# A change to a kernel

A Trainium2 kernel in raw Bass. Each change is traced through the code before it is run; then its result is given, and at the end why.

## The inputs

From the reference program:

~~~python
kernel_name = 'mk_xattn_ffn_d1_seqx_r8_160c64'
~~~

The reference program's inputs, by name, type and shape:

~~~text
x: float32 [4, 256, 256]
ctx_1024: float32 [4, 256, 128]
L0_xattn_Wq: float32 [128, 128]
L0_xattn_bq: float32 [128]
L0_xattn_Wk: float32 [128, 128]
L0_xattn_bk: float32 [128]
L0_ffn_gate_w: float32 [8, 256]
L0_ffn_w_gate: float32 [8, 128, 256]
L0_ffn_w_up: float32 [8, 128, 256]
L0_ffn_w_down: float32 [8, 256, 128]
L0_ffn_sh_gate: float32 [256, 256]
L0_ffn_sh_up: float32 [256, 256]
L0_ffn_sh_down: float32 [256, 256]
L0_ffn_se_gate_w: float32 [1, 256]
~~~

## The kernel

This version passes the check below. Parts that the changes do not touch are left out, as marked.

~~~python
from contextlib import ExitStack
import numpy as np
import concourse.bass as bass
from concourse import mybir
P = 128
B = 4
L = 256
D = 128
E = 8
LT = L // P
KT = L // P
HB = 2
HT = HB * LT
N = HB * L
UNITS = E + 2
R = E + 2
WU = 3 * KT * P
EPS = 1e-5
WARM = 8
SPLIT0 = 4
SLOTS = 4
ROWS = 32
RSQRT_SEED = float(0x5F1FFFF9)
RSQRT_STEPS = 9
RSQRT_A, RSQRT_B = 0.703952253, 2.38924456
# ... lines 26 to 29 left out
ALU = mybir.AluOpType
ACT = mybir.ActivationFunctionType
AX = mybir.AxisListType
def xattn_moe_kernel(nc, proj, x, router, ffn, out):
    with ExitStack() as ctx:
        def sb(name, shape, dt=F32):
            return ctx.enter_context(nc.sbuf_tensor(name, shape, dt))
        def sem(name):
            return ctx.enter_context(nc.semaphore(name))
        bank = [ctx.enter_context(nc.psum_tensor(f"bank{i}", [P, 512], F32)) for i in range(8)]
        gate_ps, comb_ps = bank[0], bank[2]
        acc_ps = bank[3:5]
# ... lines 42 to 46 left out
        ffn_hi = sb("ffn_hi", [P, UNITS, WU], F32R)
        ffn_lo = sb("ffn_lo", [P, UNITS, WU], F32R)
# ... lines 49 to 63 left out
        xcT = sb("xcT", [P, HB, KT, L])
        xcT_hi = sb("xcT_hi", [P, HB, KT, L], F32R)
        xcT_lo = sb("xcT_lo", [P, HB, KT, L], F32R)
# ... lines 67 to 70 left out
        probT_hi = sb("probT_hi", [P, HB, KT, L], F32R)
        probT_lo = sb("probT_lo", [P, HB, KT, L], F32R)
# ... lines 73 to 77 left out
        x1T = sb("x1T", [P, KT, B * L])
# ... lines 79 to 95 left out
        weighted = sb("weighted", [P, N])
        act_sb = sb("act_sb", [P, N])
        act_hi = sb("act_hi", [P, 2, N], F32R)
        act_lo = sb("act_lo", [P, 2, N], F32R)
# ... lines 100 to 108 left out
        warm_ready, mean_ready = sem("warm_ready"), sem("mean_ready")
        qk_ready, q_stored, k_stored = sem("qk_ready"), sem("q_stored"), sem("k_stored")
        xc_ready = [sem(f"xc_ready{b}") for b in range(B)]
        xcT_ready, xcT_hi_ready = sem("xcT_ready"), sem("xcT_hi_ready")
        energy_ready, nmax_ready, exp_ready = sem("energy_ready"), sem("nmax_ready"), sem("exp_ready")
        prob_ready, probT_ready, probT_hi_ready = sem("prob_ready"), sem("probT_ready"), sem("probT_hi_ready")
        xcT_stored = sem("xcT_stored")
        xcT_lo_ready, probT_lo_ready, nmean_ready = sem("xcT_lo_ready"), sem("probT_lo_ready"), sem("nmean_ready")
        xm_ready, x1_ready = sem("xm_ready"), sem("x1_ready")
        mean2_ready, x1c_ready, rsqrt_step = sem("mean2_ready"), sem("x1c_ready"), sem("rsqrt_step")
        xn_ready = [sem("xn_ready0"), sem("xn_ready1")]
        xnT_ready, xnT_hi_ready, xnT_lo_ready = sem("xnT_ready"), sem("xnT_hi_ready"), sem("xnT_lo_ready")
        x1T_ready, x1T_stored = sem("x1T_ready"), sem("x1T_stored")
        score_ready, margin_ready, tanh_ready = sem("score_ready"), sem("margin_ready"), sem("tanh_ready")
        comb_ready, combT_ready, combT_stored = sem("comb_ready"), sem("combT_ready"), sem("combT_stored")
        rows_stored = sem("rows_stored")
        comb_in = [sem(f"comb_in{e}") for e in range(E + 1)]
        cb_ready, gate_ready, up_ready, down_ready = (sem("cb_ready"), sem("gate_ready"), sem("up_ready"),
                                                      sem("down_ready"))
        sums_ready = sem("sums_ready")
        silu_ready, weighted_ready, act_ready = sem("silu_ready"), sem("weighted_ready"), sem("act_ready")
        act_hi_ready, act_lo_ready = sem("act_hi_ready"), sem("act_lo_ready")
        out_ready, out_stored = sem("out_ready"), sem("out_stored")
# ... lines 132 to 136 left out
        Q_BANK = [bank[3], bank[0], bank[3]]
        K_BANK = [bank[4], bank[2], bank[4]]
        UP_BANK = [bank[1], bank[7]] + [bank[2 - g % 2] for g in range(2, 2 * UNITS)]
        E_BANK = [bank[6], bank[1], bank[3], bank[4]]
        XCT_BANK = [bank[5], bank[0], bank[7], bank[5]]
        PT_BANK = [bank[7], bank[2], bank[4], bank[5]]
        XM_BANK = [bank[5], bank[0], bank[5], bank[6]]
        XNT_BANK = [bank[6], bank[1], bank[7], bank[5]]
        X1T_BANK = [bank[7], bank[2], bank[6], bank[7]]
        SCORE_BANK = [bank[5], bank[5]]
        COMBT_BANK = [bank[6], bank[6]]
        PIECES = [[(0, 0, N), (1, 0, N)], [(0, 0, N), (1, 0, L), (1, L, N)]]
        CTX = [(0, L), (L, N), (N, B * L)]
        def rsqrt_steps(norm, h, n):
            return (2 * h + norm - 1) * RSQRT_STEPS + n
        def tiles(ps):
            return ps[:, :].rearrange("p (t n) -> p t n", t=2)
        def scores_of(h):
            return SCORE_BANK[h][:, 0:HT * 2 * R].rearrange("p (t r) -> p t r", t=HT)
        def w_of(w, g, kind, k):
            c = (kind * KT + k) * P
            return w[:, g % UNITS, c:c + P]
        block = ctx.enter_context(nc.Block())
        @block.sync
        def _(sp):
            for i, (c0, c1) in enumerate(((0, C0 + L), (C0 + L, C0 + N), (C0 + N, C0 + B * L))):
                if i == 2:
                    sp.dma_start(router_sb[:], router).then_inc(router_in, 16)
                sp.dma_start(proj_sb[:, c0:c1], proj[:, c0:c1]).then_inc(proj_in[i], 16)
            for u in range(UNITS):
                if u >= SLOTS:
                    sp.wait_ge(ffn_split, u - SLOTS + 1)
                sp.dma_start(ffn_sb[:, u % SLOTS, :], ffn[u]).then_inc(ffn_in[u], 16)
                if u == SLOTS + 1:
                    sp.wait_ge(rows_stored, 1)
                    for e in range(1, E + 1):
                        sp.dma_start(comb_all[:, e, :], comb_rows[ROWS + e:ROWS + e + 1, 0:1, :]
                                     .broadcast_to([1, P, N])).then_inc(comb_in[e], 16)
            sp.wait_ge(rows_stored, 2)
            for e in range(E + 1):
                sp.wait_ge(weighted_ready, e + 1 if e < E else UNITS)
                sp.dma_start(comb_all[:, e, :], comb_rows[ROWS + e:ROWS + e + 1, 1:2, :]
                             .broadcast_to([1, P, N])).then_inc(comb_in[e], 16)
            done = 0
            for h in range(2):
                for k, c0, c1 in PIECES[h]:
                    done += 1
                    sp.wait_ge(out_ready, done)
                    sp.dma_start(out[k, :, h * N + c0:h * N + c1],
                                 x1T[:, k, h * N + c0:h * N + c1]).then_inc(out_stored, 16)
            sp.wait_ge(out_stored, 16 * done)
        @block.gpsimd
        def _(pool):
            def center(b):
                pool.wait_ge(mean_ready, b + 1)
                for i in range(b * LT, (b + 1) * LT):
                    last = pool.tensor_scalar(xc[:, i, :], x_sb[:, i, :], mv[:, i, 0:1], None, ALU.subtract)
                last.then_inc(xc_ready[b], 1)
            def store_xcT_lo(b):
                pool.wait_ge(xcT_stored, b + 1)
                pool.tensor_tensor(xcT_lo[:, b % HB], xcT[:, b % HB], xcT_hi[:, b % HB].bitcast(F32),
                                   ALU.subtract).then_inc(xcT_lo_ready, 1)
            def demean(b):
                pool.wait_ge(mean2_ready, b + 1)
                for i in range(b * LT, (b + 1) * LT):
                    last = pool.tensor_scalar(xn[:, i, :], x1[:, i, :], mv2[:, i, 0:1], None, ALU.subtract)
                last.then_inc(x1c_ready, 1)
            pool.memset(zeros[:], 0.0).then_inc(pool_step, 1)
            pool.wait_ge(pool_step, 1)
            pool.affine_select(out=ident[:], in_=zeros[:], compare_op=ALU.not_equal, fill=1.0, base=0,
                               pattern=[[-1, P]], channel_multiplier=1)
            pool.iota(iota8[:], pattern=[[0, HT], [1, E]], base=0, channel_multiplier=0,
                      allow_small_or_imprecise_dtypes=True).then_inc(const_ready, 1)
            pool.memset(select[:].bitcast(F32), 0.0)
            pool.memset(comb_parts[:].bitcast(F32), 0.0).then_inc(pool_step, 1)
            pool.wait_ge(pool_step, 2)
            for base in (0, -(E + 1)):
                pool.affine_select(out=select[:], in_=select[:], compare_op=ALU.not_equal, fill=1.0, base=base,
                                   pattern=[[0, P]], channel_multiplier=1).then_inc(pool_step, 1)
                pool.wait_ge(pool_step, 3 if base == 0 else 4)
            center(0)
            center(1)
            store_xcT_lo(0)
            pool.wait_ge(router_in, 16)
            pool.tensor_copy(router_parts[:, :, 0], router_sb[:]).then_inc(pool_step, 1)
            pool.wait_ge(pool_step, 5)
            pool.tensor_tensor(router_parts[:, :, 1], router_sb[:], router_parts[:, :, 0].bitcast(F32),
                               ALU.subtract).then_inc(router_split, 1)
            center(2)
            store_xcT_lo(1)
            demean(0)
            for u in range(UNITS):
                pool.wait_ge(ffn_hi_ready, u + 1)
                pool.tensor_tensor(ffn_lo[:, u, :], ffn_sb[:, u % SLOTS, :], ffn_hi[:, u, :].bitcast(F32),
                                   ALU.subtract).then_inc(ffn_split, 1)
                if u == 0:
                    store_xcT_lo(2)
                    store_xcT_lo(3)
                elif u == 6:
                    demean(2)
        @block.scalar
        def _(act):
# ... lines 239 to 241 left out
            def store(dst, bias, i, ps, stored, which):
                cols = slice(*CTX[i])
                act.wait_ge(qk_ready, 2 * i + which + 1)
                act.activation(dst[:, cols], ps[:, 0:CTX[i][1] - CTX[i][0]], ACT.Identity,
                               bias=bias).then_inc(stored, 1)
            def store_q(i):
                store(qT, bq, i, Q_BANK[i], q_stored, 0)
            def store_k(i):
                store(kT, bk, i, K_BANK[i], k_stored, 1)
            def split_hi(u):
                act.wait_ge(ffn_in[u], 16)
                act.copy(ffn_hi[:, u, :], ffn_sb[:, u % SLOTS, :]).then_inc(ffn_hi_ready, 1)
            def store_xcT(b):
                act.wait_ge(xcT_ready, b + 1)
                if b >= HB:
                    act.wait_ge(xm_ready, b - HB + 1)
                act.copy(xcT_hi[:, b % HB], tiles(XCT_BANK[b])).then_inc(xcT_hi_ready, 1)
            def store_plain_xcT(b):
                act.wait_ge(xcT_ready, b + 1)
                if b >= HB:
                    act.wait_ge(xcT_lo_ready, b - HB + 1)
                act.copy(xcT[:, b % HB], tiles(XCT_BANK[b])).then_inc(xcT_stored, 1)
            def load_table(func):
                act.activation(unread[:], unread_in[:], func)
            def exps(b):
                act.wait_ge(nmax_ready, b + 1)
                for t in range(LT):
                    i = b * LT + t
                    last = act.activation(pexp[:, b, t, :], tiles(E_BANK[b])[:, t, :], ACT.Exp,
                                          bias=nmax[:, i:i + 1], accum_out=psums[:, i:i + 1])
                last.then_inc(exp_ready, 1)
            def store_probT(b):
                act.wait_ge(probT_ready, b + 1)
                act.copy(probT_hi[:, b % HB], tiles(PT_BANK[b])).then_inc(probT_hi_ready, 1)
            def center(b):
                act.wait_ge(nmean_ready, 1)
                for t in range(LT):
                    last = act.activation(xc[:, b * LT + t, :], x_sb[:, b * LT + t, :], ACT.Identity,
                                          bias=nmean[:, t:t + 1])
                last.then_inc(xc_ready[b], 1)
            def scale_xn(b):
                act.wait_ge(x1c_ready, b // HB + 1)
                act.wait_ge(rsqrt_step, rsqrt_steps(2, b // HB, RSQRT_STEPS))
                for i in range(b * LT, (b + 1) * LT):
                    last = act.activation(xn[:, i, :], xn[:, i, :], ACT.Copy, scale=rstd2[:, i:i + 1])
                last.then_inc(xn_ready[0], 1)
            def store_xnT_hi(b):
                act.wait_ge(xnT_ready, b + 1)
                act.copy(xnT_hi[:, :, b * L:(b + 1) * L], tiles(XNT_BANK[b])).then_inc(xnT_hi_ready, 1)
            def store_x1T(b):
                act.wait_ge(x1T_ready, b + 1)
                act.copy(x1T[:, :, b * L:(b + 1) * L], tiles(X1T_BANK[b])).then_inc(x1T_stored, 1)
            def routing_tanh(h):
                act.wait_ge(margin_ready, h + 1)
                act.activation(tanh_sb[:], margin[:], ACT.Tanh, scale=0.5).then_inc(tanh_ready, 1)
            def store_combT(h):
                act.wait_ge(combT_ready, h + 1)
                act.copy(combT[:], COMBT_BANK[h][:, :]).then_inc(combT_stored, 1)
            def store_rows(h):
                act.wait_ge(combT_ready, h + 1)
                rows = slice(ROWS, ROWS + E + 1)
                act.copy(comb_rows[rows, h, :], COMBT_BANK[h][rows, :]).then_inc(rows_stored, 1)
            act.wait_ge(warm_ready, 1)
            load_table(ACT.Exp)
# ... lines 306 to 308 left out
            store_xcT(0)
            store_plain_xcT(0)
            exps(0)
            exps(1)
            store_probT(0)
            store_xcT(1)
            store_probT(1)
            store_plain_xcT(1)
            store_q(2)
            store_k(2)
            split_hi(0)
            center(3)
            split_hi(1)
            for b in (2, 3):
                store_xcT(b)
                store_plain_xcT(b)
            scale_xn(0)
            for b in range(HB):
                store_xnT_hi(b)
            for b in range(HB, B):
                exps(b)
            split_hi(2)
            load_table(ACT.Silu)
            between = {0: [(store_x1T, 0), (store_x1T, 1), (routing_tanh, 0), (store_probT, 2), (store_probT, 3),
                           (store_combT, 0), (store_rows, 0),
                           (split_hi, 3)],
                       4: [(scale_xn, 2)],
                       5: [(store_xnT_hi, 2), (store_xnT_hi, 3), (store_x1T, 2)],
                       6: [(store_x1T, 3), (routing_tanh, 1)], 8: [(store_rows, 1)]}
            for g in range(2 * UNITS):
                act.wait_ge(gate_ready, g + 1)
                if g >= 2:
                    act.wait_ge(weighted_ready, g - 1)
                act.activation(silu_sb[:, g % 2, :], gate_ps[:, :], ACT.Silu).then_inc(silu_ready, 1)
                if g == 0:
                    for step, i in between[0]:
                        step(i)
                act.wait_ge(act_ready, g + 1)
                if g >= 2:
                    act.wait_ge(down_ready, g - 1)
                act.copy(act_hi[:, g % 2, :], act_sb[:]).then_inc(act_hi_ready, 1)
                if g:
                    for step, i in between.get(g, []):
                        step(i)
                if SPLIT0 + g < UNITS:
                    split_hi(SPLIT0 + g)
        @block.vector
        def _(dve):
            count = [0]
            def then(ins):
                count[0] += 1
                ins.then_inc(dve_step, 1)
                dve.wait_ge(dve_step, count[0])
            def rsqrt(norm, h, first=0, last=RSQRT_STEPS):
                n0, n1 = h * HT, (h + 1) * HT
                var = (mv, mv2)[norm - 1][:, n0:n1, 1]
                y = (rstd, rstd2)[norm - 1][:, n0:n1]
                v, s, t = veps[:, n0:n1], seed[:, n0:n1], yy[:, n0:n1]
                for n in range(first, last):
                    if n == 0:
                        dve.wait_ge((mean_ready, mean2_ready)[norm - 1], (h + 1) * HB)
                    else:
                        dve.wait_ge(rsqrt_step, rsqrt_steps(norm, h, n))
                    a, c = ((-RSQRT_A, RSQRT_A * RSQRT_B), (-0.5, 1.5))[n // 3 == 2]
                    if n == 0:
                        step = dve.tensor_scalar(v, var, EPS, None, ALU.add)
                    elif n == 1:
                        step = dve.tensor_scalar(s, v.bitcast(I32), 1, None, ALU.logical_shift_right)
                    elif n == 2:
                        step = dve.tensor_scalar(y.bitcast(I32), s, -1.0, RSQRT_SEED, ALU.mult, ALU.add)
                    elif n % 3 == 0:
                        step = dve.scalar_tensor_tensor(t, y, a, y, ALU.mult, ALU.mult)
                    elif n % 3 == 1:
                        step = dve.tensor_tensor(t, t, v, ALU.mult)
                    else:
                        step = dve.scalar_tensor_tensor(y, t, c, y, ALU.add, ALU.mult)
                    step.then_inc(rsqrt_step, 1)
            def moments(src, st, m, b):
                for i in range(b * LT, (b + 1) * LT):
                    last = dve.bn_stats(st[:, i, :], src[:, i, :])
                then(last)
                for i in range(b * LT, (b + 1) * LT):
                    last = dve.bn_aggr(m[:, i, :], st[:, i, :])
                return last
            def norm1_moments(b):
                dve.wait_ge(x_in[b], 16)
                moments(x_sb, stats, mv, b).then_inc(mean_ready, 1)
            def norm1_nmean(b):
                dve.wait_ge(mean_ready, b + 1)
                dve.tensor_scalar(nmean[:], mv[:, b * LT:(b + 1) * LT, 0], -1.0, None,
                                  ALU.mult).then_inc(nmean_ready, 1)
            def row_max(b):
                dve.wait_ge(energy_ready, b + 1)
                dve.reduce_max(nmax[:, b * LT:(b + 1) * LT], tiles(E_BANK[b]), AX.X,
                               negate=True).then_inc(nmax_ready, 1)
            def normalise(b):
                dve.wait_ge(exp_ready, b + 1)
                then(dve.reciprocal(rsum[:, b * LT:(b + 1) * LT], psums[:, b * LT:(b + 1) * LT]))
                for t in range(LT):
                    i = b * LT + t
                    last = dve.tensor_scalar(pexp[:, b, t, :], pexp[:, b, t, :], rsum[:, i:i + 1], None, ALU.mult)
                last.then_inc(prob_ready, 1)
            def store_probT_lo(b):
                dve.wait_ge(probT_hi_ready, b + 1)
                dve.tensor_tensor(probT_lo[:, b % HB], tiles(PT_BANK[b]), probT_hi[:, b % HB].bitcast(F32),
                                  ALU.subtract).then_inc(probT_lo_ready, 1)
            def add_attention(b):
                dve.wait_ge(rsqrt_step, rsqrt_steps(1, b // HB, RSQRT_STEPS))
                dve.wait_ge(xm_ready, b + 1)
                for t in range(LT):
                    i = b * LT + t
                    last = dve.scalar_tensor_tensor(x1[:, i, :], tiles(XM_BANK[b])[:, t, :], rstd[:, i:i + 1],
                                                    x_sb[:, i, :], ALU.mult, ALU.add)
                last.then_inc(x1_ready, 1)
            def norm2_moments(b):
                dve.wait_ge(x1_ready, b + 1)
                moments(x1, stats2, mv2, b).then_inc(mean2_ready, 1)
            def norm2(b):
                dve.wait_ge(rsqrt_step, rsqrt_steps(2, b // HB, RSQRT_STEPS))
                for i in range(b * LT, (b + 1) * LT):
                    last = dve.tensor_scalar(xn[:, i, :], x1[:, i, :], mv2[:, i, 0:1], rstd2[:, i:i + 1],
                                             ALU.subtract, ALU.mult)
                last.then_inc(xn_ready[1], 1)
            def store_xnT_lo(b):
                dve.wait_ge(xnT_hi_ready, b + 1)
                cols = slice(b * L, (b + 1) * L)
                dve.tensor_tensor(xnT_lo[:, :, cols], tiles(XNT_BANK[b]), xnT_hi[:, :, cols].bitcast(F32),
                                  ALU.subtract).then_inc(xnT_lo_ready, 1)
            def top_two(h):
                dve.wait_ge(score_ready, h + 1)
                then(dve.tensor_reduce(score[:], scores_of(h).rearrange("p t (i r) -> p t r i", i=2), AX.X, ALU.add))
                for t in range(HT):
                    dve.max(top[:, t, :], score[:, t, 0:E])
                then(dve.tensor_copy(margin[:, :, 1], score[:, :, E]))
                dve.tensor_tensor(margin[:, :, 0], top[:, :, 0], top[:, :, 1],
                                  ALU.subtract).then_inc(margin_ready, 1)
                for t in range(HT):
                    last = dve.max_index(topi[:, t, :], top[:, t, :], score[:, t, 0:E])
                then(last)
            def combine(h):
                comb = comb_parts[:, :, ROWS:ROWS + E + 1].bitcast(F32)
                for i, pick in enumerate((pick0, pick1)):
                    last = dve.tensor_tensor(pick[:], iota8[:], topi[:, :, i:i + 1].broadcast_to([P, HT, E]),
                                             ALU.is_equal)
                then(last)
                then(dve.tensor_tensor(differ[:], pick0[:], pick1[:], ALU.subtract))
                dve.wait_ge(tanh_ready, h + 1)
                then(dve.tensor_scalar(share[:], tanh_sb[:, :, 0], 0.5, 0.5, ALU.mult, ALU.add))
                dve.tensor_scalar(comb[:, :, E], tanh_sb[:, :, 1], 0.5, 0.5, ALU.mult, ALU.add)
                then(dve.tensor_tensor(differ[:], differ[:], share[:].rearrange("p (t i) -> p t i", i=1)
                                       .broadcast_to([P, HT, E]), ALU.mult))
                last = dve.tensor_tensor(comb[:, :, 0:E], differ[:], pick1[:], ALU.add)
                if h == 0:
                    then(last)
                    then(dve.tensor_copy(comb_parts[:, :, 0:E + 1], comb))
                    last = dve.tensor_tensor(comb_parts[:, :, E + 1:2 * (E + 1)], comb,
                                             comb_parts[:, :, 0:E + 1].bitcast(F32), ALU.subtract)
                last.then_inc(comb_ready, 1)
            def finish(h, pieces):
                dve.wait_ge(x1T_stored, (h + 1) * HB)
                for k, c0, c1 in pieces:
                    if k == 0:
                        dve.wait_ge(sums_ready, h + 1)
                    else:
                        dve.wait_ge(down_ready, (h + 1) * UNITS)
                    rows = x1T[:, k, h * N + c0:h * N + c1]
                    dve.tensor_tensor(rows, acc_ps[k][:, c0:c1], rows, ALU.add).then_inc(out_ready, 1)
            dve.memset(unread_in[:], 0.0)
            dve.memset(warm[:], 0.0).then_inc(warm_ready, 1)
            for b in range(B):
                norm1_moments(b)
            norm1_nmean(3)
            row_max(0)
            rsqrt(1, 0, 0, 2)
            row_max(1)
            rsqrt(1, 0, 2, 3)
            normalise(0)
            rsqrt(1, 0, 3, 4)
            normalise(1)
            rsqrt(1, 0, 4, 7)
            store_probT_lo(0)
            rsqrt(1, 0, 7)
            store_probT_lo(1)
            for b in range(HB):
                add_attention(b)
                norm2_moments(b)
            rsqrt(2, 0)
            norm2(1)
            row_max(2)
# ... lines 498 to 501 left out
                normalise(b)
            dve.wait_ge(const_ready, 1)
            top_two(0)
            combine(0)
            store_probT_lo(2)
            store_probT_lo(3)
            after_act = {1: [(add_attention, 2)], 2: [(norm2_moments, 2)], 3: [(rsqrt, 2, 1, 0, 3)],
                         4: [(norm2, 3)], 7: [(combine, 1)]}
            after_lo = {0: [(rsqrt, 1, 1)], 1: [(add_attention, 3)], 2: [(norm2_moments, 3)],
                        3: [(rsqrt, 2, 1, 3)],
                        5: [(store_xnT_lo, 2), (store_xnT_lo, 3)], 6: [(top_two, 1)]}
            for g in range(2 * UNITS):
                dve.wait_ge(silu_ready, g + 1)
                if g == 0:
                    dve.wait_ge(cb_ready, 1)
                    weights = comb_ps[:, :]
                else:
                    e = min(g % UNITS, E)
                    dve.wait_ge(comb_in[e], 16 * (1 + (g >= UNITS and e > 0)))
                    weights = comb_all[:, e, :]
                dve.tensor_tensor(weighted[:], weights, silu_sb[:, g % 2, :], ALU.mult).then_inc(weighted_ready, 1)
                dve.wait_ge(weighted_ready, g + 1)
                dve.wait_ge(up_ready, g + 1)
                dve.tensor_tensor(act_sb[:], UP_BANK[g][:, :], weighted[:], ALU.mult).then_inc(act_ready, 1)
                for step, *args in after_act.get(g, []):
                    step(*args)
                dve.wait_ge(act_hi_ready, g + 1)
                dve.tensor_tensor(act_lo[:, g % 2, :], act_sb[:], act_hi[:, g % 2, :].bitcast(F32),
                                  ALU.subtract).then_inc(act_lo_ready, 1)
                for step, *args in after_lo.get(g, []):
                    step(*args)
                if g == UNITS:
                    finish(0, PIECES[0])
            finish(1, PIECES[1])
        @block.tensor
        def _(pe):
            def project(i):
                c0, c1 = CTX[i]
                pe.wait_ge(proj_in[i], 16)
                for w, ps, stored in ((wqT, Q_BANK[i], q_stored), (wkT, K_BANK[i], k_stored)):
                    if i == HB:
                        pe.wait_ge(stored, 1)
                    pe.matmul(ps[:, 0:c1 - c0], w, ctxT[:, c0:c1], start=True, stop=True).then_inc(qk_ready, 1)
            def transpose4(dst, src):
                for k in range(KT):
                    for t in range(LT):
                        last = pe.transpose(dst[:, k, t * P:(t + 1) * P], src[:, t, k * P:(k + 1) * P], ident[:])
                return last
            def energy(b):
                pe.wait_ge(q_stored, min(b, HB) + 1)
                pe.wait_ge(k_stored, min(b, HB) + 1)
                for t in range(LT):
                    n = b * L + t * P
                    last = pe.matmul(tiles(E_BANK[b])[:, t, :], qT[:, n:n + P], kT[:, b * L:(b + 1) * L],
                                     start=True, stop=True)
                last.then_inc(energy_ready, 1)
            def transpose_xc(b):
                pe.wait_ge(xc_ready[b], 1)
                transpose4(tiles(XCT_BANK[b]), xc[:, b * LT:(b + 1) * LT, :]).then_inc(xcT_ready, 1)
            def transpose_prob(b):
                pe.wait_ge(prob_ready, b + 1)
                transpose4(tiles(PT_BANK[b]), pexp[:, b]).then_inc(probT_ready, 1)
            def attend(b):
                for x_part, p_part, ready in ((xcT_hi, probT_hi, (xcT_hi_ready, probT_hi_ready)),
                                              (xcT_lo, probT_hi, (xcT_lo_ready,)),
                                              (xcT_hi, probT_lo, (probT_lo_ready,))):
                    for part in ready:
                        pe.wait_ge(part, b + 1)
                    for t in range(LT):
                        for k in range(KT):
                            last = pe.matmul(tiles(XM_BANK[b])[:, t, :], x_part[:, b % HB, k, t * P:(t + 1) * P],
                                             p_part[:, b % HB, k, :], start=(x_part is xcT_hi and p_part is
                                                                             probT_hi and t == 0 and k == 0),
                                             stop=(p_part is probT_lo and t == LT - 1 and k == KT - 1))
                last.then_inc(xm_ready, 1)
            def warm_up(n):
                for _ in range(n):
                    pe.matmul(comb_ps[:, :], warm[:, 0:P], warm[:], start=True, stop=True)
            def transpose_xn(b):
                pe.wait_ge(xn_ready[b % HB], b // HB + 1)
                transpose4(tiles(XNT_BANK[b]), xn[:, b * LT:(b + 1) * LT, :]).then_inc(xnT_ready, 1)
            def transpose_x1(b):
                transpose4(tiles(X1T_BANK[b]), x1[:, b * LT:(b + 1) * LT, :]).then_inc(x1T_ready, 1)
            def route(h):
                pe.wait_ge(router_split, 1)
                pe.wait_ge(xcT_stored, 4)
                pe.wait_ge(xnT_lo_ready, (h + 1) * HB)
                for t in range(HT):
                    cols = slice(h * N + t * P, h * N + (t + 1) * P)
                    parts = [(a, k) for k in range(KT) for a in (xnT_lo, xnT_hi)]
                    for i, (a, k) in enumerate(parts):
                        last = pe.matmul(scores_of(h)[:, t, :], a[:, k, cols],
                                         router_parts[:, k].rearrange("p i r -> p (i r)"),
                                         start=(i == 0), stop=(i == len(parts) - 1))
                last.then_inc(score_ready, 1)
            def transpose_comb(h):
                pe.wait_ge(comb_ready, h + 1)
                for t in range(HT):
                    last = pe.transpose(COMBT_BANK[h][:, t * P:(t + 1) * P], comb_parts[:, t, :].bitcast(F32),
                                        ident[:])
                last.then_inc(combT_ready, 1)
            def weights_of_tokens():
                pe.wait_ge(combT_stored, 1)
                pe.wait_ge(x1T_stored, 2)
                pe.matmul(comb_ps[:, :], select[:], combT[:], start=True, stop=True).then_inc(cb_ready, 1)
            def hidden(g, kind, ps):
                cols = slice(g // UNITS * N, (g // UNITS + 1) * N)
                pe.wait_ge(xnT_hi_ready, (g // UNITS + 1) * HB)
                parts = [(w, a, k) for w, a in ((ffn_hi, xnT_hi), (ffn_lo, xnT_hi), (ffn_hi, xnT_lo))
                         for k in range(KT)]
                for i, (w, a, k) in enumerate(parts):
                    if i == 4:
                        pe.wait_ge(xnT_lo_ready, (g // UNITS + 1) * HB)
                    last = pe.matmul(ps[:, :], w_of(w, g, kind, k), a[:, k, cols],
                                     start=(i == 0), stop=(i == len(parts) - 1))
                return last
            def down(g):
                if g == 0:
                    pe.wait_ge(exp_ready, 3)
                    pe.wait_ge(probT_lo_ready, 3)
                if g == UNITS:
                    pe.wait_ge(out_ready, len(PIECES[0]))
                for parts, ready in ((((ffn_hi, act_hi), (ffn_lo, act_hi)), act_hi_ready),
                                     (((ffn_hi, act_lo),), act_lo_ready)):
                    pe.wait_ge(ready, g + 1)
                    for k in range(KT):
                        for w, a in parts:
                            last = pe.matmul(acc_ps[k][:, :], w_of(w, g, 2, k), a[:, g % 2, :],
                                             start=(g % UNITS == 0 and w is ffn_hi and a is act_hi),
                                             stop=(g % UNITS == UNITS - 1 and a is act_lo))
                        if k == 0 and g % UNITS == UNITS - 1 and parts[0][1] is act_lo:
                            last.then_inc(sums_ready, 1)
                last.then_inc(down_ready, 1)
            def before_second(step, b):
                if (step, b) == (transpose_prob, 2):
                    pe.wait_ge(exp_ready, 4)
                elif (step, b) == (transpose_prob, 3):
                    pe.wait_ge(margin_ready, 1)
                elif (step, b) == (transpose_xc, 2):
                    pe.wait_ge(probT_lo_ready, 1)
                elif (step, b) == (transpose_xc, 3):
                    pe.wait_ge(x1_ready, 1)
                elif (step, b) == (attend, 2):
                    pe.wait_ge(probT_lo_ready, 4)
                elif (step, b) == (attend, 3):
                    pe.wait_ge(rows_stored, 1)
                elif (step, b) == (transpose_xn, 2):
                    pe.wait_ge(act_ready, 2)
                elif (step, b) == (transpose_xn, 3):
                    pe.wait_ge(x1_ready, 3)
                elif (step, b) == (transpose_x1, 2):
                    pe.wait_ge(x1_ready, 4)
                elif (step, b) == (transpose_x1, 3):
                    pe.wait_ge(xnT_lo_ready, 3)
                elif (step, b) == (transpose_comb, 1):
                    pe.wait_ge(x1T_stored, 3)
# ... lines 658 to 663 left out
            energy(0)
            energy(1)
            project(2)
            transpose_prob(0)
            transpose_xc(1)
            transpose_prob(1)
            pe.wait_ge(xcT_stored, 1)
            attend(0)
            pe.wait_ge(xcT_stored, 2)
            attend(1)
            for b in (2, 3):
                before_second(transpose_xc, b)
                transpose_xc(b)
            energy(2)
            energy(3)
            warm_up(WARM)
            transpose_xn(0)
            transpose_xn(1)
            pe.wait_ge(xcT_stored, 3)
            transpose_x1(0)
            transpose_x1(1)
            between = {1: [(attend, 2), (attend, 3)],
                       5: [(transpose_xn, 2), (transpose_xn, 3), (transpose_x1, 2)],
                       6: [(transpose_x1, 3), (route, 1)], 8: [(transpose_comb, 1)]}
            for g in range(2 * UNITS):
                if g < UNITS:
                    pe.wait_ge(ffn_split, g + 1)
                if g >= 1:
                    pe.wait_ge(silu_ready, g)
                if g == 1:
                    before_second(transpose_prob, 2)
                    transpose_prob(2)
                    before_second(transpose_prob, 3)
                    transpose_prob(3)
                hidden(g, 0, gate_ps).then_inc(gate_ready, 1)
                if g == 0:
                    route(0)
                if g == 1:
                    transpose_comb(0)
                    pe.wait_ge(x1T_stored, 1)
                elif g == 2:
                    pe.wait_ge(act_ready, 1)
                    pe.wait_ge(weighted_ready, 1)
                elif g >= 3:
                    pe.wait_ge(act_ready, g - 1)
                hidden(g, 1, UP_BANK[g]).then_inc(up_ready, 1)
                if g == 1:
                    weights_of_tokens()
# ... lines 712 to 717 left out
def kernel(x, ctx_1024, L0_xattn_Wq, L0_xattn_bq, L0_xattn_Wk, L0_xattn_bk, L0_ffn_gate_w, L0_ffn_w_gate,
# ... lines 719 to 721 left out
    def rows(a):
        return np.asarray(a, dtype=np.float32)
# ... lines 724 to 728 left out
    def hidden_blocks(experts, shared):
        w = np.concatenate([rows(experts), rows(shared).reshape(2, P, L)], axis=0)
        return w.reshape(UNITS, P, KT, P).transpose(0, 3, 2, 1).reshape(UNITS, P, KT * P)
# ... lines 732 to 737 left out
    args = [nc.dram_tensor(name, a.shape, F32, kind="ExternalInput").ap() for name, a in arrays.items()]
    out = nc.dram_tensor("out", (KT, P, B * L), F32, kind="ExternalOutput").ap()
# ... lines 740 to 743 left out
~~~

## The check

Each version is built for the chip and then run in the instruction-level simulator with its race detector on. The run must end, and the outputs must be finite and agree with the reference within bounds. A version can fail by a data race, a semaphore race, a deadlock, NaN or inf, wrong values, a read of memory that it has not written, or a refusal by the build. The simulator fills memory that was never written with NaN and refuses most reads of bytes that still belong to an earlier tile.

## Change 1, to the kernel above

~~~diff
--- before.py
+++ after.py
@@ -112,8 +112,9 @@
         xcT_ready, xcT_hi_ready = sem("xcT_ready"), sem("xcT_hi_ready")
         energy_ready, nmax_ready, exp_ready = sem("energy_ready"), sem("nmax_ready"), sem("exp_ready")
         prob_ready, probT_ready, probT_hi_ready = sem("prob_ready"), sem("probT_ready"), sem("probT_hi_ready")
-        xcT_stored = sem("xcT_stored")
-        xcT_lo_ready, probT_lo_ready, nmean_ready = sem("xcT_lo_ready"), sem("probT_lo_ready"), sem("nmean_ready")
+        xcT_stored = {b: sem(f"xcT_stored{b}") for b in (0, 2, 3)}
+        xcT_lo_ready = [sem(f"xcT_lo_ready{b}") for b in range(B)]
+        probT_lo_ready, nmean_ready = sem("probT_lo_ready"), sem("nmean_ready")
         xm_ready, x1_ready = sem("xm_ready"), sem("x1_ready")
         mean2_ready, x1c_ready, rsqrt_step = sem("mean2_ready"), sem("x1c_ready"), sem("rsqrt_step")
         xn_ready = [sem("xn_ready0"), sem("xn_ready1")]
@@ -145,7 +146,10 @@
         X1T_BANK = [bank[7], bank[2], bank[6], bank[7]]
         SCORE_BANK = [bank[5], bank[5]]
         COMBT_BANK = [bank[6], bank[6]]
-        PIECES = [[(0, 0, N), (1, 0, N)], [(0, 0, N), (1, 0, L), (1, L, N)]]
+        def columns(g):
+            return [slice(0, N)] if g < 2 * UNITS - 1 else [slice(0, L), slice(L, N)]
+        PIECES = [[(k, cols.start, cols.stop) for cols in columns((h + 1) * UNITS - 1) for k in range(KT)]
+                  for h in range(2)]
         CTX = [(0, L), (L, N), (N, B * L)]
         def rsqrt_steps(norm, h, n):
             return (2 * h + norm - 1) * RSQRT_STEPS + n
@@ -156,6 +160,12 @@
         def w_of(w, g, kind, k):
             c = (kind * KT + k) * P
             return w[:, g % UNITS, c:c + P]
+        def store_out(engine, h, pieces):
+            for i in pieces:
+                k, c0, c1 = PIECES[h][i]
+                engine.wait_ge(out_ready, h * len(PIECES[0]) + i + 1)
+                engine.dma_start(out[k, :, h * N + c0:h * N + c1],
+                                 x1T[:, k, h * N + c0:h * N + c1]).then_inc(out_stored, 16)
         block = ctx.enter_context(nc.Block())
         @block.sync
         def _(sp):
@@ -177,14 +187,9 @@
                 sp.wait_ge(weighted_ready, e + 1 if e < E else UNITS)
                 sp.dma_start(comb_all[:, e, :], comb_rows[ROWS + e:ROWS + e + 1, 1:2, :]
                              .broadcast_to([1, P, N])).then_inc(comb_in[e], 16)
-            done = 0
             for h in range(2):
-                for k, c0, c1 in PIECES[h]:
-                    done += 1
-                    sp.wait_ge(out_ready, done)
-                    sp.dma_start(out[k, :, h * N + c0:h * N + c1],
-                                 x1T[:, k, h * N + c0:h * N + c1]).then_inc(out_stored, 16)
-            sp.wait_ge(out_stored, 16 * done)
+                store_out(sp, h, range(0, len(PIECES[h]), 1 + h))
+            sp.wait_ge(out_stored, 16 * (len(PIECES[0]) + len(PIECES[1])))
         @block.gpsimd
         def _(pool):
             def center(b):
@@ -193,9 +198,9 @@
                     last = pool.tensor_scalar(xc[:, i, :], x_sb[:, i, :], mv[:, i, 0:1], None, ALU.subtract)
                 last.then_inc(xc_ready[b], 1)
             def store_xcT_lo(b):
-                pool.wait_ge(xcT_stored, b + 1)
+                pool.wait_ge(xcT_stored[b], 1)
                 pool.tensor_tensor(xcT_lo[:, b % HB], xcT[:, b % HB], xcT_hi[:, b % HB].bitcast(F32),
-                                   ALU.subtract).then_inc(xcT_lo_ready, 1)
+                                   ALU.subtract).then_inc(xcT_lo_ready[b], 1)
             def demean(b):
                 pool.wait_ge(mean2_ready, b + 1)
                 for i in range(b * LT, (b + 1) * LT):
@@ -223,7 +228,6 @@
             pool.tensor_tensor(router_parts[:, :, 1], router_sb[:], router_parts[:, :, 0].bitcast(F32),
                                ALU.subtract).then_inc(router_split, 1)
             center(2)
-            store_xcT_lo(1)
             demean(0)
             for u in range(UNITS):
                 pool.wait_ge(ffn_hi_ready, u + 1)
@@ -259,8 +263,8 @@
             def store_plain_xcT(b):
                 act.wait_ge(xcT_ready, b + 1)
                 if b >= HB:
-                    act.wait_ge(xcT_lo_ready, b - HB + 1)
-                act.copy(xcT[:, b % HB], tiles(XCT_BANK[b])).then_inc(xcT_stored, 1)
+                    act.wait_ge(xcT_lo_ready[b - HB], 1)
+                act.copy(xcT[:, b % HB], tiles(XCT_BANK[b])).then_inc(xcT_stored[b], 1)
             def load_table(func):
                 act.activation(unread[:], unread_in[:], func)
             def exps(b):
@@ -313,7 +317,6 @@
             store_probT(0)
             store_xcT(1)
             store_probT(1)
-            store_plain_xcT(1)
             store_q(2)
             store_k(2)
             split_hi(0)
@@ -327,11 +330,10 @@
                 store_xnT_hi(b)
             for b in range(HB, B):
                 exps(b)
-            split_hi(2)
             load_table(ACT.Silu)
-            between = {0: [(store_x1T, 0), (store_x1T, 1), (routing_tanh, 0), (store_probT, 2), (store_probT, 3),
+            between = {0: [(routing_tanh, 0), (store_x1T, 0), (store_x1T, 1), (store_probT, 2), (store_probT, 3),
                            (store_combT, 0), (store_rows, 0),
-                           (split_hi, 3)],
+                           (split_hi, 2), (split_hi, 3)],
                        4: [(scale_xn, 2)],
                        5: [(store_xnT_hi, 2), (store_xnT_hi, 3), (store_x1T, 2)],
                        6: [(store_x1T, 3), (routing_tanh, 1)], 8: [(store_rows, 1)]}
@@ -343,15 +345,17 @@
                 if g == 0:
                     for step, i in between[0]:
                         step(i)
-                act.wait_ge(act_ready, g + 1)
                 if g >= 2:
                     act.wait_ge(down_ready, g - 1)
-                act.copy(act_hi[:, g % 2, :], act_sb[:]).then_inc(act_hi_ready, 1)
+                for i, cols in enumerate(columns(g)):
+                    act.wait_ge(act_ready, g + 1 + i)
+                    act.copy(act_hi[:, g % 2, cols], act_sb[:, cols]).then_inc(act_hi_ready, 1)
                 if g:
                     for step, i in between.get(g, []):
                         step(i)
                 if SPLIT0 + g < UNITS:
                     split_hi(SPLIT0 + g)
+            store_out(act, 1, range(1, len(PIECES[1]), 2))
         @block.vector
         def _(dve):
             count = [0]
@@ -408,6 +412,10 @@
                     i = b * LT + t
                     last = dve.tensor_scalar(pexp[:, b, t, :], pexp[:, b, t, :], rsum[:, i:i + 1], None, ALU.mult)
                 last.then_inc(prob_ready, 1)
+            def store_xcT_lo(b):
+                dve.wait_ge(xcT_hi_ready, b + 1)
+                dve.tensor_tensor(xcT_lo[:, b % HB], tiles(XCT_BANK[b]), xcT_hi[:, b % HB].bitcast(F32),
+                                  ALU.subtract).then_inc(xcT_lo_ready[b], 1)
             def store_probT_lo(b):
                 dve.wait_ge(probT_hi_ready, b + 1)
                 dve.tensor_tensor(probT_lo[:, b % HB], tiles(PT_BANK[b]), probT_hi[:, b % HB].bitcast(F32),
@@ -466,11 +474,11 @@
                 last.then_inc(comb_ready, 1)
             def finish(h, pieces):
                 dve.wait_ge(x1T_stored, (h + 1) * HB)
-                for k, c0, c1 in pieces:
-                    if k == 0:
-                        dve.wait_ge(sums_ready, h + 1)
+                for i, (k, c0, c1) in enumerate(pieces):
+                    if h == 0 and k == 1:
+                        dve.wait_ge(down_ready, UNITS)
                     else:
-                        dve.wait_ge(down_ready, (h + 1) * UNITS)
+                        dve.wait_ge(sums_ready, i + 1 + h)
                     rows = x1T[:, k, h * N + c0:h * N + c1]
                     dve.tensor_tensor(rows, acc_ps[k][:, c0:c1], rows, ALU.add).then_inc(out_ready, 1)
             dve.memset(unread_in[:], 0.0)
@@ -487,7 +495,9 @@
             normalise(1)
             rsqrt(1, 0, 4, 7)
             store_probT_lo(0)
-            rsqrt(1, 0, 7)
+            rsqrt(1, 0, 7, 8)
+            store_xcT_lo(1)
+            rsqrt(1, 0, 8)
             store_probT_lo(1)
             for b in range(HB):
                 add_attention(b)
@@ -505,9 +515,10 @@
             combine(0)
             store_probT_lo(2)
             store_probT_lo(3)
-            after_act = {1: [(add_attention, 2)], 2: [(norm2_moments, 2)], 3: [(rsqrt, 2, 1, 0, 3)],
+            rsqrt(1, 1, 0, 3)
+            after_act = {0: [(rsqrt, 1, 1, 3, 6)], 1: [(add_attention, 2)], 2: [(norm2_moments, 2)], 3: [(rsqrt, 2, 1, 0, 3)],
                          4: [(norm2, 3)], 7: [(combine, 1)]}
-            after_lo = {0: [(rsqrt, 1, 1)], 1: [(add_attention, 3)], 2: [(norm2_moments, 3)],
+            after_lo = {0: [(rsqrt, 1, 1, 6)], 1: [(add_attention, 3)], 2: [(norm2_moments, 3)],
                         3: [(rsqrt, 2, 1, 3)],
                         5: [(store_xnT_lo, 2), (store_xnT_lo, 3)], 6: [(top_two, 1)]}
             for g in range(2 * UNITS):
@@ -522,12 +533,15 @@
                 dve.tensor_tensor(weighted[:], weights, silu_sb[:, g % 2, :], ALU.mult).then_inc(weighted_ready, 1)
                 dve.wait_ge(weighted_ready, g + 1)
                 dve.wait_ge(up_ready, g + 1)
-                dve.tensor_tensor(act_sb[:], UP_BANK[g][:, :], weighted[:], ALU.mult).then_inc(act_ready, 1)
+                for cols in columns(g):
+                    dve.tensor_tensor(act_sb[:, cols], UP_BANK[g][:, cols], weighted[:, cols],
+                                      ALU.mult).then_inc(act_ready, 1)
                 for step, *args in after_act.get(g, []):
                     step(*args)
-                dve.wait_ge(act_hi_ready, g + 1)
-                dve.tensor_tensor(act_lo[:, g % 2, :], act_sb[:], act_hi[:, g % 2, :].bitcast(F32),
-                                  ALU.subtract).then_inc(act_lo_ready, 1)
+                for i, cols in enumerate(columns(g)):
+                    dve.wait_ge(act_hi_ready, g + 1 + i)
+                    dve.tensor_tensor(act_lo[:, g % 2, cols], act_sb[:, cols], act_hi[:, g % 2, cols].bitcast(F32),
+                                      ALU.subtract).then_inc(act_lo_ready, 1)
                 for step, *args in after_lo.get(g, []):
                     step(*args)
                 if g == UNITS:
@@ -562,11 +576,13 @@
                 pe.wait_ge(prob_ready, b + 1)
                 transpose4(tiles(PT_BANK[b]), pexp[:, b]).then_inc(probT_ready, 1)
             def attend(b):
-                for x_part, p_part, ready in ((xcT_hi, probT_hi, (xcT_hi_ready, probT_hi_ready)),
-                                              (xcT_lo, probT_hi, (xcT_lo_ready,)),
-                                              (xcT_hi, probT_lo, (probT_lo_ready,))):
-                    for part in ready:
-                        pe.wait_ge(part, b + 1)
+                pe.wait_ge(xcT_hi_ready, b + 1)
+                pe.wait_ge(probT_hi_ready, b + 1)
+                for x_part, p_part in ((xcT_hi, probT_hi), (xcT_lo, probT_hi), (xcT_hi, probT_lo)):
+                    if x_part is xcT_lo:
+                        pe.wait_ge(xcT_lo_ready[b], 1)
+                    elif p_part is probT_lo:
+                        pe.wait_ge(probT_lo_ready, b + 1)
                     for t in range(LT):
                         for k in range(KT):
                             last = pe.matmul(tiles(XM_BANK[b])[:, t, :], x_part[:, b % HB, k, t * P:(t + 1) * P],
@@ -584,7 +600,7 @@
                 transpose4(tiles(X1T_BANK[b]), x1[:, b * LT:(b + 1) * LT, :]).then_inc(x1T_ready, 1)
             def route(h):
                 pe.wait_ge(router_split, 1)
-                pe.wait_ge(xcT_stored, 4)
+                pe.wait_ge(xcT_stored[3], 1)
                 pe.wait_ge(xnT_lo_ready, (h + 1) * HB)
                 for t in range(HT):
                     cols = slice(h * N + t * P, h * N + (t + 1) * P)
@@ -623,15 +639,18 @@
                     pe.wait_ge(out_ready, len(PIECES[0]))
                 for parts, ready in ((((ffn_hi, act_hi), (ffn_lo, act_hi)), act_hi_ready),
                                      (((ffn_hi, act_lo),), act_lo_ready)):
-                    pe.wait_ge(ready, g + 1)
-                    for k in range(KT):
-                        for w, a in parts:
-                            last = pe.matmul(acc_ps[k][:, :], w_of(w, g, 2, k), a[:, g % 2, :],
-                                             start=(g % UNITS == 0 and w is ffn_hi and a is act_hi),
-                                             stop=(g % UNITS == UNITS - 1 and a is act_lo))
-                        if k == 0 and g % UNITS == UNITS - 1 and parts[0][1] is act_lo:
-                            last.then_inc(sums_ready, 1)
-                last.then_inc(down_ready, 1)
+                    for c, cols in enumerate(columns(g)):
+                        pe.wait_ge(ready, g + 1 + c)
+                        for k in range(KT):
+                            for w, a in parts:
+                                last = pe.matmul(acc_ps[k][:, cols], w_of(w, g, 2, k), a[:, g % 2, cols],
+                                                 start=(g % UNITS == 0 and w is ffn_hi and a is act_hi),
+                                                 stop=(g % UNITS == UNITS - 1 and a is act_lo and
+                                                       cols.stop == N))
+                            if a is act_lo and (g == 2 * UNITS - 1 or (g == UNITS - 1 and k == 0)):
+                                last.then_inc(sums_ready, 1)
+                if g < 2 * UNITS - 1:
+                    last.then_inc(down_ready, 1)
             def before_second(step, b):
                 if (step, b) == (transpose_prob, 2):
                     pe.wait_ge(exp_ready, 4)
@@ -667,9 +686,9 @@
             transpose_prob(0)
             transpose_xc(1)
             transpose_prob(1)
-            pe.wait_ge(xcT_stored, 1)
+            pe.wait_ge(xcT_stored[0], 1)
             attend(0)
-            pe.wait_ge(xcT_stored, 2)
+            pe.wait_ge(xcT_lo_ready[1], 1)
             attend(1)
             for b in (2, 3):
                 before_second(transpose_xc, b)
@@ -679,7 +698,7 @@
             warm_up(WARM)
             transpose_xn(0)
             transpose_xn(1)
-            pe.wait_ge(xcT_stored, 3)
+            pe.wait_ge(xcT_stored[2], 1)
             transpose_x1(0)
             transpose_x1(1)
             between = {1: [(attend, 2), (attend, 3)],
@@ -688,13 +707,13 @@
             for g in range(2 * UNITS):
                 if g < UNITS:
                     pe.wait_ge(ffn_split, g + 1)
-                if g >= 1:
-                    pe.wait_ge(silu_ready, g)
                 if g == 1:
                     before_second(transpose_prob, 2)
                     transpose_prob(2)
                     before_second(transpose_prob, 3)
                     transpose_prob(3)
+                if g >= 1:
+                    pe.wait_ge(silu_ready, g)
                 hidden(g, 0, gate_ps).then_inc(gate_ready, 1)
                 if g == 0:
                     route(0)
~~~

### Trace

1. Hunks in order.
- Semaphores: `xcT_stored` becomes a dict for b = 0, 2, 3; `xcT_lo_ready` becomes one per b.
- `columns(g)` halves N at g = 19; `PIECES[1]` becomes (0,0,L), (1,0,L), (0,L,N), (1,L,N).
- New `store_out`; sp stores pieces 0, 1 of h = 0 and 0, 2 of h = 1; final wait 96.
- pool: `store_xcT_lo` uses the new semaphores; the call for b = 1 goes.
- act: `store_plain_xcT(1)` goes; `split_hi(2)` moves into `between[0]`; `routing_tanh(0)` moves first; `act_hi` copied per column half; act stores pieces 1, 3.
- dve: new `store_xcT_lo` reading `XCT_BANK[1]` = bank0; `finish` waits on `sums_ready`; `rsqrt(1, 1)` cut into three parts; `act_sb`, `act_lo` per half.
- pe: `attend`, `route` and three waits on the new semaphores; `down` per half into `acc_ps` (bank3, bank4); `silu_ready` wait moved below `transpose_prob`.

2. Dict keys. `xcT_stored[b]` is indexed with 0, 2, 3 on act and pool, and 0, 2, 3 on pe. Key 1 is never used. Each new semaphore gets one increment and waits for 1.

3. Bank0 for b = 1. pe writes it in `transpose_xc(1)`; act copies in `store_xcT(1)` and increments `xcT_hi_ready` to 2; dve `store_xcT_lo(1)` waits `xcT_hi_ready >= 2`, so act's read is complete. The old second reader on act is removed. The next writer of bank0 is `attend(1)` (`XM_BANK[1]`), preceded by `pe.wait_ge(xcT_lo_ready[1], 1)`. One PSUM input, two SBUF operands on dve: the same form as `store_probT_lo`, and legal with a single PSUM tensor input.

4. Waits lost with `store_plain_xcT(1)` and pool `store_xcT_lo(1)`: `xcT_ready >= 2` (still waited in `store_xcT(1)`) and `xcT_stored >= 2`. Slot 1 of `xcT` is now first written by `store_plain_xcT(3)`, read by pool after `xcT_stored[3]`. Pool overwrites `xcT_lo[:, 1]` for b = 3; its reader `attend(1)` is covered by act's `xm_ready >= 2` in `store_xcT(3)`, ahead of the increment of `xcT_stored[3]`. Closed through that chain.

5. Cycle in the early order? dve: `store_probT_lo(0)`, `store_xcT_lo(1)`, `store_probT_lo(1)`. act: `store_probT(0)`, `store_xcT(1)` needs only `xcT_ready >= 2`, which needs `prob_ready >= 1` and `xc_ready[1]`. Both come earlier on dve and pool. No cycle. `rsqrt(1,0,7,8)` then `rsqrt(1,0,8)` wait 7 and 8 and reach 9.

6. `rsqrt(1, 1)` counts: `rsqrt_steps(1,1,n)` = 18 + n. After `rsqrt(2, 0)` the count is 18. Steps 0–2 before the loop reach 21, steps 3–5 after act 0 wait 21..23, steps 6–8 wait 24..26 and reach 27. `add_attention(2)` at g = 1 waits 27. Met. Scratch columns 4:8 are used by nothing between the parts.

7. `split_hi(2)` later. It waits `ffn_in[2]`, issued by sp without a wait (u < SLOTS). pe needs `ffn_split >= 3` only at g = 2. `between[0]` needs pe's g = 1 work (`transpose_prob(2)`, `transpose_comb(0)`), which needs `ffn_split >= 2`, given by `split_hi(1)` earlier. sp u = 4, 5 need `ffn_split` 1, 2; u = 6 needs 3 after `rows_stored >= 1`, and act does `store_rows(0)` then `split_hi(2)`. The order of `ffn_hi_ready` stays 0, 1, 2, 3, 4. No cycle.

8. `routing_tanh(0)` first: `margin_ready >= 1` comes from `top_two(0)`, which needs `route(0)`; `route` needs `xcT_stored[3]` and `xnT_lo_ready >= 2`, neither behind `store_x1T`. No cycle.

9. Does moving `silu_ready` expose banks of `transpose_prob`? `PT_BANK[2]` = bank4, last read as `E_BANK[3]` by `row_max(3)` and `exps(3)`; `exp_ready >= 4` covers both. `PT_BANK[3]` = bank5, scores read by `top_two(0)`'s reduce; `margin_ready >= 1` covers it. Earlier act reads of bank5 (`store_plain_xcT(3)`) are covered in `route`. `hidden(1, 0, gate_ps)` still follows the `silu_ready` wait.

10. Counts at g = 19. `act_ready`: 19 before, then 20, 21; act waits 20, 21; `act_hi_ready` 20, 21; dve and `down` wait `g + 1 + i` = 20, 21; `act_lo_ready` likewise. Halves of `act_sb` are disjoint SBUF columns. `down_ready` ends at 19; the largest wait is act at g = 19, 18, and `finish(0)`, 10. In `down(9)` k = 0 increments `sums_ready`, k = 1's matmul increments `down_ready`: separate instructions.

11. `sums_ready`: 1 from g = 9; at g = 19, (c0,k0) → 2, (c0,k1) → 3, (c1,k0) → 4, (c1,k1) → 5. `finish(1)` waits `i + 1 + h` = 2, 3, 4, 5, matching the order of `PIECES[1]`. `out_ready` 3..6; sp waits 3, 5, act waits 4, 6; six DMAs give 96. Only the full 96 is waited on. No deadlock, and the values are whole: all three products of a piece precede its increment, and at g = 19 `start` is false.

12. PSUM banks in the last `down`. `acc_ps[k]` is one [128, 512] fp32 tensor, 2 KiB per partition: one bank. The act_lo pass of `down(19)` issues:
- M1 bank3[:, 0:256], `sums_ready` → 2
- M2 bank4[:, 0:256], → 3
- wait `act_lo_ready >= 21`
- M3 bank3[:, 256:512], → 4
- M4 bank4[:, 256:512], → 5.

dve `finish(1)`: R0 reads bank3[:, 0:256] after 2; R1 reads bank4[:, 0:256] after 3.
Question: what orders R0 against M3? M3 waits only for `act_lo_ready >= 21`, which dve increments in the g = 19 loop, before `finish(1)` begins. pe's only wait on `out_ready` is under `g == UNITS`, for 2. R0 waits for 2, not 4. So R0 and M3 are unordered, both on bank3, all 128 partitions. The same holds for R1 and M4 on bank4. Once 21 is met, M3 follows M2 at once, just as R0 is released by M1.

13. Do disjoint columns make it safe? The Trainium skill, "PSUM — Partial Sum Buffer", states that a TensorE write and a VectorE read on the same bank and quadrant collide even at different addresses, and that PSUM must be guarded by bank and quadrant. Both accesses cover all four quadrants. In the passing code the k = 0 read came after the last write to bank3, with only bank4 still being written, and k = 1 waited for `down_ready`; that separation is gone. This is a bank conflict.

14. A second point: the accumulation group. `stop` is set only where `cols.stop == N`, so M1 and M2 carry no stop, and R0, R1 read while the group on the bank is open. The same skill page says a synchronised read in the middle of a group is allowed by hardware; neither read is synchronised against M3, M4. The call of `down(g)` lies in lines left out.

15. Remaining: act's `store_out` is a plain DMA from the ACT queue, SBUF to DRAM, waiting on `out_ready`; pieces are disjoint in `x1T` and `out`. No space change beyond five more semaphores.

16. Weighing. Counts agree and no cycle was found. The fault is structural on every schedule: dve's reads of the first halves of bank3 and bank4 have no ordering with pe's writes of the second halves. The remaining doubt is whether the detector judges by bank or by byte. The forecast is a data race as a PSUM bank conflict in `finish(1)` against `down(19)`.

Verdict before the run: it fails with a data race (chance of passing: 22 in 100).

### Result

The version failed with a data race.

~~~text
PsumBankConflict: PSUM bank conflict (core 0): DVE READ(bank3) and the earlier PE WRITE(bank3) both use PSUM bank 3, partitions 0-31, and nothing orders them: the earlier instruction is PE instruction #548 and engine DVE is only synchronized with PE instructions through #546.
Prior Instruction I-1631 :  PE Matmult wait:S[act_lo_ready]>=21 out=[dt.float32@bank3_set+256:[[512, 128], [1, 256]]] in=[dt.float32r@act_lo_set+768:[[1024, 128], [1, 256]], dt.float32r@ffn_hi_set+7424:[[7680, 128], [1, 128]]] start_tensor_calc=False stop_tensor_calc=True tile_size=(128, 128) tile_position=(0, 0)  update:S[sums_ready]++1
Current Instruction I-834 : DVE TensorTensor wait:S[sums_ready]>=2 out=[dt.float32@x1T_set+512:[[2048, 128], [1, 256]]] in=[dt.float32@bank3_set:[[512, 128], [1, 256]], dt.float32@x1T_set+512:[[2048, 128], [1, 256]]] op=AluOpType.add  update:S[out_ready]++1
~~~

## Trying a fix

Step 12 found it. PE #548, `wait:S[act_lo_ready]>=21`, is its M3; DVE is synchronized only through #546, M1, by `sums_ready` >= 2. The repair puts both bank3 reads behind M3 and both bank4 reads behind M4: counts 4 and 5, without stalling PE between halves.

~~~diff
--- before.py
+++ after.py
@@ -479,5 +479,5 @@
                         dve.wait_ge(down_ready, UNITS)
                     else:
-                        dve.wait_ge(sums_ready, i + 1 + h)
+                        dve.wait_ge(sums_ready, 1 + h * (3 + k))
                     rows = x1T[:, k, h * N + c0:h * N + c1]
                     dve.tensor_tensor(rows, acc_ps[k][:, c0:c1], rows, ALU.add).then_inc(out_ready, 1)
~~~

For h = 1 the waits become 4, 5, 4, 5, so each bank is read only after its last write, M3 or M4. For h = 0 the wait stays 1. The total of 5 is reached without any wait on `out_ready` in `down(19)`, so no cycle arises. The half-width copies, pieces and split stores stay. The remaining risk is a second fault hidden by this late one, or one resting on left-out lines. Chance of passing: 91 in 100.

The patched version passed the check.

The run confirms that waits of 4 and 5 give an order the checker accepts; the patched version was not run on a chip. The patch cures the fault and adds no wait to PE. It gives up reading a first column half while PE still writes the second half of the same bank. Piece (0, L, N) also stands behind (1, 0, L), whose count 5 comes from M4. The index `i` in `finish` is now unused. The bank4 waits were not tested alone.

## Why change 1 failed

The Trainium skill, "PSUM — Partial Sum Buffer", states that two engines on one bank and quadrant collide whatever the addresses, so disjoint columns give no protection.

Before the change, the last write of each bank covered all N columns. The k = 0 read waited for `sums_ready`, given by the last matmul into bank3, and the k = 1 read waited for `down_ready`, given by the last matmul into bank4.

On a chip (not run), an overlap in time would raise a collision error and could corrupt the read, by that page.

The trace in hindsight. Steps 12 and 13 decided it, and both hold. The doubt in step 16, bank or byte, is settled: the message names a bank and partitions 0-31 although the column ranges are disjoint. Step 12's "pe's only wait on `out_ready`" holds for the printed lines, while the call of `down(g)` is left out, as step 14 said; the message shows I-1631 carrying just the `act_lo_ready` wait. The bank4 pair of step 12 was not reported; the patched version orders it by the count 5.

To carry over. When a matmul output in one PSUM bank is split into column pieces so that another engine can read a piece early, check that every TensorE write to that bank and quadrant is ordered with the read: the reader waits for it, or TensorE waits for the read before it writes. A wait for the write to the piece's own columns alone is not enough.
